# Expert feed-forward phase: resident second-layer weights, per-tile streaming of first-layer weights, and a single full-precision down projection

A Trainium2 kernel in raw Bass, reviewed for correctness before it was run.

## The reference

~~~python
import numpy as np
import jax
import jax.numpy as jnp
def _softmax(x, axis=-1):
    return jax.nn.softmax(x, axis=axis)
def _gelu(x):
    return jax.nn.gelu(x, approximate=True)
def _silu(x):
    return jax.nn.silu(x)
def _sigmoid(x):
    return jax.nn.sigmoid(x)
def _layernorm(x, axis=-1, eps=1e-05):
    m = jnp.mean(x, axis=axis, keepdims=True)
    v = jnp.var(x, axis=axis, keepdims=True)
    return (x - m) / jnp.sqrt(v + eps)
def _scatter_add(tgt, idx, src, axis=0):
    return tgt.at[idx].add(src)
def _segment_sum(src, seg, n):
    return jax.ops.segment_sum(src, seg, n)
kernel_name = 'mk_seq_preln_d1_jaxref_r4_13ca23'
def setup_inputs(seed: int=0):
    np.random.seed(seed)
    _w = jnp.asarray
    def _L0_attn_setup():
        import jax, jax.numpy as jnp
        import numpy as np
        EMBED = 256
        EXPAND = 128
        B, T = (4, 512)
        PI = 3.141592653589793
        EPS = 1e-05
        def _gla_scan(q, k, v, g):
            Bq, Tq, H, Dk = q.shape
            Dv = v.shape[-1]
            scale = Dk ** (-0.5)
            def step(S, inp):
                qt, kt, vt, gt = inp
                S = S * jnp.exp(gt)[..., None] + kt[..., None] * vt[..., None, :]
                o = jnp.einsum('bhk,bhkv->bhv', qt * scale, S)
                return (S, o)
            S0 = jnp.zeros((Bq, H, Dk, Dv), q.dtype)
            seq = tuple((jnp.moveaxis(a, 1, 0) for a in (q, k, v, g)))
            _, out = jax.lax.scan(step, S0, seq)
            return jnp.moveaxis(out, 0, 1)
        key = jax.random.key(seed)
        ks = jax.random.split(key, 8)
        std = 0.02
        return {'x': jax.random.normal(ks[0], (B, T, EMBED), jnp.float32), 'wq': jax.random.normal(ks[1], (EMBED, EMBED), jnp.float32) * std, 'wk': jax.random.normal(ks[2], (EMBED, EMBED), jnp.float32) * std, 'wv': jax.random.normal(ks[3], (EMBED, EMBED), jnp.float32) * std, 'wo': jax.random.normal(ks[4], (EMBED, EMBED), jnp.float32) * std, 'wg1': jax.random.normal(ks[5], (EMBED, EXPAND), jnp.float32) * std, 'wg2': jax.random.normal(ks[6], (EXPAND, EMBED), jnp.float32) * std, 'norm_w': jnp.ones((EMBED,), jnp.float32)}
    _L0_attn_in = _L0_attn_setup()
    def _L0_ffn_setup():
        import jax, jax.numpy as jnp
        import numpy as np
        E, D, F = (8, 256, 1024)
        B, S = (4, 512)
        def _layernorm(x, g, b, eps=1e-05):
            mu = jnp.mean(x, axis=-1, keepdims=True)
            var = jnp.var(x, axis=-1, keepdims=True)
            return (x - mu) * jax.lax.rsqrt(var + eps) * g + b
        key = jax.random.key(seed)
        ks = jax.random.split(key, 5)
        return {'input_features': jax.random.normal(ks[0], (B, S, D), jnp.float32), 'centroids': jax.random.normal(ks[1], (E, D), jnp.float32) * 0.1, 'ln_g': jnp.ones((E, D), jnp.float32), 'ln_b': jnp.zeros((E, D), jnp.float32), 'w1': jax.random.normal(ks[2], (E, F, D), jnp.float32) * (1.0 / np.sqrt(D).astype(np.float32)), 'b1': jnp.zeros((E, F), jnp.float32), 'w2': jax.random.normal(ks[3], (E, D, F), jnp.float32) * (1.0 / np.sqrt(F).astype(np.float32)), 'b2': jnp.zeros((E, D), jnp.float32)}
    _L0_ffn_in = _L0_ffn_setup()
    _d = {'L0_attn_x': _L0_attn_in['x'], 'L0_attn_wq': _L0_attn_in['wq'], 'L0_attn_wk': _L0_attn_in['wk'], 'L0_attn_wv': _L0_attn_in['wv'], 'L0_attn_wo': _L0_attn_in['wo'], 'L0_attn_wg1': _L0_attn_in['wg1'], 'L0_attn_wg2': _L0_attn_in['wg2'], 'L0_attn_norm_w': _L0_attn_in['norm_w'], 'L0_ffn_centroids': _L0_ffn_in['centroids'], 'L0_ffn_ln_g': _L0_ffn_in['ln_g'], 'L0_ffn_ln_b': _L0_ffn_in['ln_b'], 'L0_ffn_w1': _L0_ffn_in['w1'], 'L0_ffn_b1': _L0_ffn_in['b1'], 'L0_ffn_w2': _L0_ffn_in['w2'], 'L0_ffn_b2': _L0_ffn_in['b2']}
    _x0 = _d['L0_attn_x']
    _d['L0_attn_x'] = jax.random.normal(jax.random.fold_in(jax.random.key(seed), 1), (8, 512, 256), dtype=_x0.dtype)
    del _x0
    return _d
def reference(L0_attn_x, L0_attn_wq, L0_attn_wk, L0_attn_wv, L0_attn_wo, L0_attn_wg1, L0_attn_wg2, L0_attn_norm_w, L0_ffn_centroids, L0_ffn_ln_g, L0_ffn_ln_b, L0_ffn_w1, L0_ffn_b1, L0_ffn_w2, L0_ffn_b2):
    def _L0_attn_ref(x, wq, wk, wv, wo, wg1, wg2, norm_w):
        import jax, jax.numpy as jnp
        import numpy as np
        EMBED = 256
        EXPAND = 128
        B, T = (4, 512)
        PI = 3.141592653589793
        EPS = 1e-05
        def _gla_scan(q, k, v, g):
            Bq, Tq, H, Dk = q.shape
            Dv = v.shape[-1]
            scale = Dk ** (-0.5)
            def step(S, inp):
                qt, kt, vt, gt = inp
                S = S * jnp.exp(gt)[..., None] + kt[..., None] * vt[..., None, :]
                o = jnp.einsum('bhk,bhkv->bhv', qt * scale, S)
                return (S, o)
            S0 = jnp.zeros((Bq, H, Dk, Dv), q.dtype)
            seq = tuple((jnp.moveaxis(a, 1, 0) for a in (q, k, v, g)))
            _, out = jax.lax.scan(step, S0, seq)
            return jnp.moveaxis(out, 0, 1)
        Bx, Tx, E = x.shape
        d = EXPAND
        H = E // d
        q = jax.nn.silu(x @ wq)
        k = jax.nn.sigmoid(x @ wk)
        v = x @ wv
        f = 1.0 - k
        log_f = jnp.log(f)
        q4 = q.reshape(Bx, Tx, H, d)
        k4 = k.reshape(Bx, Tx, H, d)
        v4 = v.reshape(Bx, Tx, H, d)
        f4 = f.reshape(Bx, Tx, H, d)
        g4 = log_f.reshape(Bx, Tx, H, d)
        sign_f = jnp.sign(f4 - 0.5)
        theta = jnp.cumsum(sign_f, axis=1) * PI
        sin, cos = (jnp.sin(theta), jnp.cos(theta))
        qr = jnp.concatenate([q4 * cos, q4 * sin], axis=-1)
        kr = jnp.concatenate([k4 * cos, k4 * sin], axis=-1)
        g = jnp.concatenate([g4, g4], axis=-1)
        out = _gla_scan(qr, kr, v4, g)
        out = out.reshape(Bx, Tx, E)
        gate = jax.nn.sigmoid(x @ wg1 @ wg2)
        out = out * gate
        mu = jnp.mean(out, axis=-1, keepdims=True)
        var = jnp.mean(jnp.square(out - mu), axis=-1, keepdims=True)
        out = (out - mu) * jax.lax.rsqrt(var + EPS) * norm_w
        return out @ wo
    def _L0_ffn_ref(input_features, centroids, ln_g, ln_b, w1, b1, w2, b2):
        import jax, jax.numpy as jnp
        import numpy as np
        E, D, F = (8, 256, 1024)
        B, S = (4, 512)
        def _layernorm(x, g, b, eps=1e-05):
            mu = jnp.mean(x, axis=-1, keepdims=True)
            var = jnp.var(x, axis=-1, keepdims=True)
            return (x - mu) * jax.lax.rsqrt(var + eps) * g + b
        Bf, Sf, Df = input_features.shape
        x = input_features.reshape(-1, Df)
        aff = x @ centroids.T
        assign = jnp.argmax(aff, axis=1)
        order = jnp.argsort(assign)
        xs = x[order]
        es = assign[order]
        alpha = jax.nn.sigmoid(jnp.take_along_axis(aff[order], es[:, None], axis=1))
        nE = centroids.shape[0]
        y = jnp.zeros_like(xs)
        for e in range(nE):
            h = _layernorm(xs, ln_g[e], ln_b[e])
            h = jax.nn.relu(h @ w1[e].T + b1[e])
            ye = xs + h @ w2[e].T + b2[e]
            y = y + jnp.where((es == e)[:, None], ye, 0.0)
        out_sorted = alpha * y + (1.0 - alpha) * xs
        inv = jnp.argsort(order)
        return out_sorted[inv].reshape(Bf, Sf, Df)
    x = L0_attn_x
    x = x + _L0_attn_ref(_layernorm(x, axis=-1), L0_attn_wq, L0_attn_wk, L0_attn_wv, L0_attn_wo, L0_attn_wg1, L0_attn_wg2, L0_attn_norm_w)
    x = x + _L0_ffn_ref(_layernorm(x, axis=-1), L0_ffn_centroids, L0_ffn_ln_g, L0_ffn_ln_b, L0_ffn_w1, L0_ffn_b1, L0_ffn_w2, L0_ffn_b2)
    return x
_drawn_inputs = setup_inputs
def setup_inputs(seed=0):
    import zlib
    import numpy as np
    out = dict(_drawn_inputs(seed))
    spreads = {'L0_attn_norm_w': (1.0, 0.2),
     'L0_ffn_ln_g': (1.0, 0.2),
     'L0_ffn_ln_b': (0.0, 0.277),
     'L0_ffn_b1': (0.0, 0.273),
     'L0_ffn_b2': (0.0, 0.1)}
    factors = {}
    for name, (base, spread) in spreads.items():
        noise = np.random.default_rng([zlib.crc32(name.encode()), seed]).standard_normal(out[name].shape)
        drawn = base * np.exp(spread * noise) if base else spread * noise
        out[name] = jnp.asarray(drawn.astype(out[name].dtype))
    for name, factor in factors.items():
        out[name] = (out[name] * factor).astype(out[name].dtype)
    return out
~~~

## The kernel before

This version passed the check below.

Parts that the change does not touch are left out, as marked.

~~~python
from contextlib import ExitStack
from collections import namedtuple
import numpy as np
import concourse.bass as bass
from concourse import mybir
ALU = mybir.AluOpType
ACT = mybir.ActivationFunctionType
F32 = mybir.dt.float32
BF16 = mybir.dt.bfloat16
F32R = mybir.dt.float32r
I32 = mybir.dt.int32
U8 = mybir.dt.uint8
AX_X = mybir.AxisListType.X
P = 128
EPS = 1e-5
Step = namedtuple("Step", "half par of")
def before(s, n):
    v = s.par - n
    return Step(s.half + v // s.of, v % s.of, s.of)
def number(s):
    return s.half * s.of + s.par
def need(eng, sem, per, s, k):
    base = per * s.par + k + 1
    if not isinstance(s.half, int):
        eng.wait_ge(sem, s.half * (s.of * per) + base)
    elif s.of * per * s.half + base > 1:
        eng.wait_ge(sem, s.of * per * s.half + base)
def start_at_one(eng, sems):
    for s in sems:
        eng.sem_inc(s, 1)
def build_program(nc, x, wq, wk, wv, wo, wg1, wg2, norm_w, centroids_t, ln_g, ln_b, w1_t, b1, w2_t, b2, out):
    NSEQ, T, D = x.shape
    G1 = wg1.shape[1]
    E = b2.shape[0]
    F = w1_t.shape[1] // (E * (D // P))
    TJ = T // P
    DC = D // P
    H = D // P
    NCH = H * TJ
    FC = F // P
    N = NSEQ * T
    NT = N // P
    TILES = NT + E - 1
    TS = TILES + 1
    LEVELS = 7
    HALF = P // 2
    QSCALE = (2.0 * P) ** -0.5
    RW = 2 * D + 1
    SKIP = 2 * N
    SLOTS = 4
    PAIRS = NCH // 2
    LAST = (TILES - 1) // SLOTS
    assert D == 2 * P and T == 4 * P and G1 == P and NSEQ % 2 == 0 and E == 8
    rows = nc.dram_tensor("routed_rows", (N, RW), F32, kind="Internal").ap()
    ctx = ExitStack()
    with ctx:
        def sb(name, shape, dt):
            return ctx.enter_context(nc.sbuf_tensor(name, shape, dt))
        def sem(name):
            return ctx.enter_context(nc.semaphore(name))
        w1_sb = sb("w1_sb", [P, E * DC * F], F32)
        PHASE1_AB = 24576
        ARENA = 33808
        arena_at = nc.sbuf_base
        arena = sb("arena", [P, ARENA], F32)
        class Layout:
            def __init__(self, at, end):
                self.at, self.end = at, end
            def take(self, n):
                self.at += n
                assert self.at <= self.end, (self.at, self.end)
                return arena[:, self.at - n:self.at]
            def take_rounded(self, name, n):
                self.take(n)
                return nc.alloc_sbuf_tensor_at(name, [P, n], F32R, offset=arena_at + 4 * (self.at - n))[:, :]
# ... lines 76 to 99 left out
        xn2 = lay.take(TJ * D)
        xn2_t = lay.take(DC * T)
        row_sb = lay.take(TJ * RW + 4)[:, 0:TJ * RW]
        wo_sb = lay.take(DC * D)
        mask_f = xn2[:, 0:LEVELS * 2 * HALF]
        lay3 = Layout(0, PHASE1_AB)
        w2_sb = lay3.take(E * FC * D)
        w2_high = [lay3.take_rounded(f"w2_high{i}", FC * D) for i in range(2)]
        w2_low = [lay3.take_rounded(f"w2_low{i}", FC * D) for i in range(2)]
        lay3 = Layout(PHASE1_AB, ARENA)
        gathered = [lay3.take(RW + 3)[:, 0:RW] for _ in range(SLOTS)]
        h_sb = lay3.take(F)
        h_high = lay3.take_rounded("h_high", F)
        h_low = lay3.take_rounded("h_low", F)
        w1_now = lay3.take(DC * F)
        lay2 = Layout(PHASE1_AB, ARENA)
        WIDE = NT * E
        aff_max = lay2.take(NT)
        is_max = lay2.take(WIDE)
        first = lay2.take(NT)
        onehot = lay2.take(WIDE)
# ... lines 121 to 170 left out
        bank_a = [ctx.enter_context(nc.psum_tensor(f"bank_a{i}", [P, 512], F32)) for i in range(2)]
        bank_l = [ctx.enter_context(nc.psum_tensor(f"bank_l{i}", [P, 512], F32)) for i in range(2)]
        bank_b = [ctx.enter_context(nc.psum_tensor(f"bank_b{i}", [P, 512], F32)) for i in range(2)]
        bank_c = [ctx.enter_context(nc.psum_tensor(f"bank_c{i}", [P, 512], F32)) for i in range(2)]
        s_x = [sem(f"x_loaded{i}") for i in range(2)]
        s_xres = sem("xres_loaded")
        s_row_out = sem("rows_stored")
        s_wqk = sem("wqk_loaded")
        s_wvg = sem("wvg_loaded")
        s_wo_in = sem("wo_loaded")
        s_small = sem("small_loaded")
        s_w1 = sem("w1_loaded")
        s_w2 = sem("w2_loaded")
        s_b2 = sem("b2_loaded")
        s_const = sem("constants_ready")
        s_setup = sem("setup_step")
        s_held = sem("wait_held")
        s_wo = sem("wo_scaled")
# ... lines 189 to 242 left out
        s_inv = sem("inverse_done")
        s_idx = sem("indices_ready")
        s_take = sem("take_idx_ready")
        s_rows = [sem(f"rows_gathered{i}") for i in range(SLOTS)]
        s_zt = sem("z_transposed")
        s_xl = sem("xl_ready")
        s_h = sem("h_done")
        s_hb = sem("h_biased")
        s_now = sem("w1_now_ready")
        s_wh = sem("w2_high_ready")
        s_wl = [sem(f"w2_low{i}_ready") for i in range(2)]
        s_hl = sem("h_low_ready")
        s_hr = sem("h_high_ready")
        s_ye = sem("y_done")
        s_yb = sem("y_biased")
        s_yo = sem("y_ready")
        s_put = sem("put_idx_ready")
        s_out = [sem(f"rows_out{i}") for i in range(SLOTS)]
        s_mask = sem("mask_made")
        def tiles(buf, w=D):
# ... lines 263 to 272 left out
        K_EVEN, Q_EVEN, Q_ODD, K_ODD = 0, P, 2 * P, 3 * P
        PAIR = 4 * P
# ... lines 275 to 282 left out
        KEY, QUERY = (K_EVEN, K_ODD), (Q_EVEN, Q_ODD)
# ... lines 284 to 302 left out
        def seq_rows(ap, s):
            if isinstance(s.half, int):
                return ap[number(s)]
            return ap[bass.ds(number(s), 1)].squeeze(0)
        def need_apart(eng, sem, per, s, k):
            need(eng, sem, per, s, k)
            eng.sem_inc(s_held, 1)
# ... lines 310 to 313 left out
        def aff_of(c):
            if isinstance(c.half, int):
                return aff[:, number(c) * TJ * E:(number(c) + 1) * TJ * E]
            return aff[:, bass.ds(number(c) * (TJ * E), TJ * E)]
        def expert_of(t):
            if isinstance(t.half, int):
                return tile_expert[0:1, number(t):number(t) + 1]
            return tile_expert[0:1, bass.ds(number(t), 1)]
        def ones_wide():
            return ones[:, 0:1].broadcast_to([P, WIDE])
        def low_w2(eng, t, n):
            e = eng.value_load(expert_of(t), min_val=0, max_val=E - 1)
            need(eng, s_ye, 1, before(t, 2), 1)
            need(eng, s_wh, 2, t, n + 1)
            w = FC * D // 2
            eng.tensor_tensor(w2_low[t.par % 2][:, n * w:(n + 1) * w], w2_sb[:, bass.ds(e * (FC * D) + n * w, w)],
                              w2_high[t.par % 2][:, n * w:(n + 1) * w], ALU.subtract).then_inc(s_wl[n], 1)
        block = ctx.enter_context(nc.Block())
        def pipeline(eng, step):
            def at(i):
                a = Step(i // 2, i % 2, 2)
                step(a if i < NSEQ else None, before(a, 1) if 0 < i <= NSEQ else None, before(a, 2) if i > 1 else None,
                     before(a, -1) if i + 1 < NSEQ else None)
            for i in range(2):
                at(i)
# ... lines 339 to 342 left out
            for i in range(NSEQ - 2, NSEQ + 2):
                at(i)
        def rounds(eng, turn):
            for i in range(SLOTS):
                turn(Step(0, i, SLOTS))
# ... lines 348 to 350 left out
            for i in range((LAST - 1) * SLOTS, TILES):
                turn(Step(i // SLOTS, i % SLOTS, SLOTS))
        def exists(t):
            return not isinstance(t.half, int) or number(t) < TILES
        @block.sync
        def _(sp):
            sp.sem_inc(s_row_out, 16)
            sp.dma_start(tiles(x_sb[0]), x_t[0]).then_inc(s_x[0], 16)
            sp.dma_start(wk_sb.rearrange("p (c n) -> p c n", c=DC), wk.rearrange("(c p) n -> p c n", p=P)).then_inc(s_wqk, 16)
            sp.dma_start(wq_sb.rearrange("p (c n) -> p c n", c=DC), wq.rearrange("(c p) n -> p c n", p=P)).then_inc(s_wqk, 16)
            sp.dma_start(tiles(x_sb[1]), x_t[1]).then_inc(s_x[1], 16)
            sp.dma_start(wo_sb.rearrange("p (c n) -> p c n", c=DC), wo.rearrange("(c p) n -> p c n", p=P)).then_inc(s_wo_in, 16)
            sp.dma_start(norm_col[:, :], norm_w).then_inc(s_wo_in, 16)
            sp.dma_start(cent_sb[:, :], centroids_t).then_inc(s_small, 16)
            sp.dma_start(g_col[:, :], ln_g).then_inc(s_small, 16)
            sp.dma_start(b_col[:, :], ln_b).then_inc(s_small, 16)
            sp.dma_start(b1_col[:, :], b1).then_inc(s_small, 16)
            for e in range(E):
                sp.dma_start(w1_sb[:, e * DC * F:(e + 1) * DC * F], w1_t[:, e * DC * F:(e + 1) * DC * F]).then_inc(s_w1, 16)
            def step(a, b, c, nxt):
                if nxt is not None and b is not None:
                    need_apart(sp, s_xn, TJ, b, TJ)
                    sp.dma_start(tiles(x_sb[nxt.par]), seq_rows(x_t, nxt)).then_inc(s_x[nxt.par], 16)
                if b is not None:
                    need_apart(sp, s_x1, 2, b, 0)
                    sp.dma_start(tiles(x_res), seq_rows(x_t, b)).then_inc(s_xres, 16)
                if c is not None:
                    need_apart(sp, s_zn, TJ, c, TJ)
                    need_apart(sp, s_base, 1, c, 1)
                    need_apart(sp, s_alpha, 1, c, 1)
                    sp.dma_start(seq_rows(rows_t, c), tiles(row_sb, RW)).then_inc(s_row_out, 16)
                if a is None and b is not None:
                    need(sp, s_o, 2, b, 2)
                    need(sp, s_og, 2, b, 2)
                    for e in range(E):
                        w = slice(e * FC * D, (e + 1) * FC * D)
                        sp.dma_start(w2_sb[:, w], w2_t[:, w]).then_inc(s_w2, 16)
            pipeline(sp, step)
            need(sp, s_y, 2, Step(NSEQ // 2 - 1, 1, 2), 2)
            sp.wait_ge(s_row_out, 16 * NSEQ + 16)
            sp.dma_start(b2_sb, b2.rearrange("e f -> (e f)").partition_broadcast(P)).then_inc(s_b2, 16)
        @block.gpsimd
        def _(pool):
            start_at_one(pool, [*s_ve.values(), *s_rstd.values(), s_tree, s_qk, s_q0, s_base, s_take, s_put, s_wl[1]])
            made = 0
            def own(ins):
                nonlocal made
                made += 1
                ins.then_inc(s_setup, 1)
                pool.wait_ge(s_setup, made)
# ... lines 401 to 425 left out
            def norm(n, s):
                need_apart(pool, s_mom[n], TJ, s, TJ)
                pool.tensor_scalar(var_eps[n][:, :], mom[n][:, :, 1], EPS, None, ALU.add).then_inc(s_ve[n], 1)
                need(pool, s_ve[n], 1, s, 1)
                pool.tensor_tensor(rstd[n][:, :], var_eps[n][:, :], minus_half[:, :], ALU.pow).then_inc(s_rstd[n], 1)
            def step(a, b, c, nxt):
                if c is not None:
                    need(pool, s_on, TJ, c, 0)
                    norm("o", c)
                if a is not None:
# ... lines 436 to 438 left out
                    for l in range(1, LEVELS + 1):
                        if l > 1:
                            need(pool, s_tree, LEVELS, a, l - 1)
                        two = tree(dec, l - 1).rearrange("p (n two) -> p n two", two=2)
                        pool.tensor_tensor(tree(dec, l), two[:, :, 0], two[:, :, 1], ALU.mult).then_inc(s_tree, 1)
                if c is not None:
                    need(pool, s_xn2, TJ, c, 0)
                    norm("u", c)
                if a is not None:
                    need(pool, s_q, H, a, H)
                    need(pool, s_k, H, a, H)
                    need(pool, s_dz, H, a, 0)
                    pool.tensor_tensor(split_chunks(qk), split_chunks(q_raw), keys(kq[a.par]), ALU.mult).then_inc(s_qk, 1)
                    need(pool, s_o, 2, before(a, 2), 2)
                    pool.tensor_tensor(queries(kq[a.par]), q_raw.rearrange("p (m s) -> p m s", s=2 * P),
                                       tree(dec, 0).rearrange("p (m s) -> p m s", s=2 * P), ALU.mult).then_inc(s_q0, 1)
                if nxt is not None:
                    need(pool, s_xn, TJ, nxt, 0)
                    norm("x", nxt)
                if c is not None:
# ... lines 459 to 461 left out
                    pool.wait_ge(s_row_out, number(c) * 16 + 16)
                    pool.tensor_tensor(tiles(row_sb, RW)[:, :, D:2 * D], tiles(x1), tiles(xn2), ALU.add).then_inc(s_base, 1)
            norm("x", Step(0, 0, 2))
            make_masks()
            pipeline(pool, step)
            pool.wait_ge(s_aff, NSEQ + 1)
            made += 1 + 4 * LEVELS
            own(pool.iota(iota_r, pattern=[[1, P]], base=0, channel_multiplier=0, allow_small_or_imprecise_dtypes=True))
# ... lines 470 to 476 left out
            pool.wait_ge(s_row_out, 16 * NSEQ + 16)
            pool.wait_ge(s_idx, 3)
            def gather(t):
                p = t.par
                need(pool, s_yo, 1, before(t, SLOTS), 1)
                pool.tensor_copy(take_now[:, p:p + 1], column(take_idx, t)).then_inc(s_take, 1)
                need_apart(pool, s_take, 1, t, 1)
                pool.indirect_dma_start(out=gathered[p], out_offset=None, in_=rows,
                                        in_offset=bass.IndirectOffsetOnAxis(ap=take_now[:, p:p + 1], axis=0)).then_inc(s_rows[p], 16)
            def scatter(t):
                p = t.par
                if not isinstance(t.half, int) or t.half > 0:
                    pool.wait_ge(s_out[p], t.half * 16)
                pool.tensor_copy(put_now[:, p:p + 1], column(put_idx, t)).then_inc(s_put, 1)
                need_apart(pool, s_put, 1, t, 1)
                need_apart(pool, s_yo, 1, t, 1)
                pool.indirect_dma_start(out=out, out_offset=bass.IndirectOffsetOnAxis(ap=put_now[:, p:p + 1], axis=0),
                                        in_=y_out[p], in_offset=None, bounds_check=N - 1, oob_is_err=False).then_inc(s_out[p], 16)
            for p in range(SLOTS):
                gather(Step(0, p, SLOTS))
            low_w2(pool, Step(0, 0, SLOTS), 1)
            def turn(t):
                if exists(before(t, -1)):
                    low_w2(pool, before(t, -1), 1)
                if exists(before(t, -SLOTS)):
                    gather(before(t, -SLOTS))
                scatter(t)
            rounds(pool, turn)
            for p in range(SLOTS):
                pool.wait_ge(s_out[p], 16 * ((TILES - p + SLOTS - 1) // SLOTS))
        @block.scalar
        def _(act):
            start_at_one(act, [s_mix, s_xn, s_f, s_on, s_xnt, s_k, s_qs, s_g1, s_v, s_gate, s_kt, s_ont, s_xn2, s_xn2t, s_aff, s_alpha, s_zn, s_xl, s_now, s_wh, s_hr])
            act.dma_start(wg1_sb.rearrange("p (c n) -> p c n", c=DC), wg1.rearrange("(c p) n -> p c n", p=P)).then_inc(s_wvg, 16)
            act.dma_start(wv_sb.rearrange("p (c n) -> p c n", c=DC), wv.rearrange("(c p) n -> p c n", p=P)).then_inc(s_wvg, 16)
            act.dma_start(wg2_sb, wg2).then_inc(s_wvg, 16)
            def copy(dst, src):
                return act.activation(dst, src, ACT.Copy)
            def mix(b, l, h):
                need(act, s_lev, H * LEVELS, b, H * (l - 1) + h + 1 if l > 0 else 0)
                if l == 0:
                    need(act, s_k, H, b, h + 1)
                for odd in range(2):
                    if l > 0:
                        need(act, s_up, 2 * H * LEVELS, b, 2 * (H * (l - 1) + h) + odd + 1)
                    copy(mixed_to(k_mix[l % 2], h, l, odd), mixed_from(kq[b.par], h, l, odd)).then_inc(s_mix, 1)
            def normed(n, dst, src, s, j, done):
                act.activation(dst, tiles(src)[:, j], ACT.Identity, bias=shift[n][:, j:j + 1],
                               scale=rstd[n][:, j:j + 1]).then_inc(done, 1)
# ... lines 526 to 530 left out
            def xn_copy(a, i):
                need(act, s_tp, DC, a, i + 1)
                if i == 0:
                    need(act, s_gz, 2, a, 0)
                copy(xn_t[:, i * T:(i + 1) * T], bank_a[i][:, :]).then_inc(s_xnt, 1)
            def k_sigmoid(a, h):
                need(act, s_kz, H, a, h + 1)
                if h == 0:
                    need(act, s_k7, 1, before(a, 2), 1)
                act.activation(keys(kq[a.par], h), split_chunks(bank_a[h][:, :]), ACT.Sigmoid).then_inc(s_k, 1)
            def one_minus_k(a, h):
                if h == 0:
                    need(act, s_up, 2 * H * LEVELS, before(a, 2), 2 * H * LEVELS)
                need(act, s_k, H, a, h + 1)
                act.activation(split_chunks(tree(decay[a.par], 0)[:, h * T:(h + 1) * T]), keys(kq[a.par], h), ACT.Copy,
                               bias=1.0, scale=-1.0).then_inc(s_f, 1)
            def q_sigmoid(a, h):
                need(act, s_qz, H, a, h + 1)
                if h == 0:
                    need(act, s_qk, 1, a, 0)
                    need(act, s_q0, 1, a, 0)
                act.activation(q_raw[:, h * T:(h + 1) * T], bank_a[h][:, :], ACT.Sigmoid).then_inc(s_qs, 1)
            def o_norm(c, j):
                need(act, s_shift["o"], 1, c, 1)
                normed("o", tiles(o_sb)[:, j], o_sb, c, j, s_on)
            def o_copy(c, i):
                need(act, s_ot, DC, c, i + 1)
                if i == 0:
                    need(act, s_y, 2, c, 0)
                copy(o_t[:, i * T:(i + 1) * T], bank_c[i][:, :]).then_inc(s_ont, 1)
            def g1_copy(a):
                need(act, s_g1z, 1, a, 1)
                copy(g1_t, bank_a[0][:, :]).then_inc(s_g1, 1)
            def k_tok_copies(b):
                need(act, s_k7, 1, b, 1)
                need(act, s_kv, 2, b, 0)
                copy(k_tok[:, 0:512], bank_b[0][:, :]).then_inc(s_kt, 1)
                copy(k_tok[:, 512:768], bank_b[1][:, 0:256]).then_inc(s_kt, 1)
            def xn2_norm(c):
                need(act, s_shift["u"], 1, c, 1)
# ... lines 571 to 575 left out
            def xn2_copies(c):
                need(act, s_affz, 1, c, 0)
                for i in range(DC):
                    need(act, s_t2, DC, c, i + 1)
                    copy(xn2_t[:, i * T:(i + 1) * T], bank_c[i][:, :]).then_inc(s_xn2t, 1)
            def v_copy(a, i):
                if i == 0:
                    need(act, s_o, 2, before(a, 2), 2)
                need(act, s_vz, 2, a, i + 1)
                copy(v_sb[a.par][:, i * 512:(i + 1) * 512], bank_a[1 - i][:, :]).then_inc(s_v, 1)
            def gate_sigmoid(a, i):
                if i == 0:
                    need(act, s_og, 2, before(a, 2), 2)
                need(act, s_gz, 2, a, i + 1)
                act.activation(gate[a.par][:, i * 512:(i + 1) * 512], bank_a[1 - i][:, :], ACT.Sigmoid).then_inc(s_gate, 1)
            def affinities(c):
                need(act, s_affz, 1, c, 1)
                need(act, s_best, 1, c, 1)
                copy(aff_of(c), bank_c[0][:, 0:TJ * E]).then_inc(s_aff, 1)
                act.activation(tiles(row_sb, RW)[:, :, 2 * D], aff_best[:, :], ACT.Sigmoid).then_inc(s_alpha, 1)
            def zn_norm(c):
                need(act, s_shift["z"], 1, c, 1)
# ... lines 598 to 644 left out
            act.wait_ge(s_small, 64)
            act.wait_ge(s_idx, 3)
            def gains(t):
                e = act.value_load(expert_of(t), min_val=0, max_val=E - 1)
                need(act, s_zt, 1, t, 1)
                need(act, s_h, 2, before(t, 2), 2)
                for i in range(DC):
                    act.activation(xl_t[t.par % 2][:, i * P:(i + 1) * P], bank_b[0][:, i * P:(i + 1) * P], ACT.Identity,
                                   bias=b_col[:, bass.ds(e * DC + i, 1)], scale=g_col[:, bass.ds(e * DC + i, 1)]).then_inc(s_xl, 1)
            def copy_w1(t, n):
                e = act.value_load(expert_of(t), min_val=0, max_val=E - 1)
                need(act, s_h, 2, before(t, 1), n + 1)
                w = slice(n * F // 2, (n + 1) * F // 2)
                src = w1_sb[:, bass.ds(e * (DC * F), DC * F)].rearrange("p (c f) -> p c f", c=DC)
                copy(w1_now.rearrange("p (c f) -> p c f", c=DC)[:, :, w], src[:, :, w]).then_inc(s_now, 1)
            def high_w2(t, n):
                e = act.value_load(expert_of(t), min_val=0, max_val=E - 1)
                need(act, s_ye, 1, before(t, 2), 1)
                w = FC * D // 2
                copy(w2_high[t.par % 2][:, n * w:(n + 1) * w], w2_sb[:, bass.ds(e * (FC * D) + n * w, w)]).then_inc(s_wh, 1)
            def relu(t):
                need(act, s_ye, 1, t, 0)
                for i in range(2):
                    need(act, s_hb, 2, t, i + 1)
                    w = slice(i * F // 2, (i + 1) * F // 2)
                    act.activation(h_high[:, w], h_sb[:, w], ACT.Relu).then_inc(s_hr, 1)
            def turn(t):
                relu(t)
                one = before(t, -1) if exists(before(t, -1)) else None
                two = before(t, -2) if exists(before(t, -2)) else None
                if one is not None:
                    high_w2(one, 0)
                if two is not None:
                    copy_w1(two, 0)
                if one is not None:
                    high_w2(one, 1)
                if two is not None:
                    gains(two)
                    copy_w1(two, 1)
            act.wait_ge(s_w1, 16 * E)
            act.wait_ge(s_w2, 16 * E)
            act.wait_ge(s_row_out, 16 * NSEQ + 16)
            t0, t1 = Step(0, 0, SLOTS), Step(0, 1, SLOTS)
            for n in range(2):
                copy_w1(t0, n)
            gains(t0)
            gains(t1)
            for n in range(2):
                high_w2(t0, n)
            for n in range(2):
                copy_w1(t1, n)
            rounds(act, turn)
        @block.tensor
        def _(pe):
            start_at_one(pe, [s_tp, s_kz, s_qz, s_g1z, s_vz, s_gz, s_dz, s_lev, s_k7, s_kv, s_o, s_ot, s_y, s_t2, s_affz, s_zt, s_h, s_ye])
            def level(b, l, h):
                buf = kq[b.par]
                if l == 0:
                    need(pe, s_q0, 1, b, 1)
                need(pe, s_mix, 2 * H * LEVELS, b, 2 * (H * l + h + 1))
                need(pe, s_pick, 2 * LEVELS, b, 2 * max(l - 1, 0))
# ... lines 706 to 751 left out
            def diagonal(a, h):
                need(pe, s_qk, 1, a, 1)
                need(pe, s_gate, 2, a, h + 1)
                pe.matmul(bank_a[1 - h][:, :], ones[:, :], qk[:, h * T:(h + 1) * T], start=True, stop=True).then_inc(s_dz, 1)
            def k_transposes(b):
                need(pe, s_up, 2 * H * LEVELS, b, 2 * H * LEVELS)
# ... lines 758 to 776 left out
            def outputs(b, half, between=None):
                need(pe, s_pick, 2 * LEVELS, b, 2 * LEVELS)
                need(pe, s_state, 5, b, 5)
                for c in (2 * half, 2 * half + 1):
                    for h in range(H):
# ... lines 782 to 788 left out
                        if (c % 2, h) == (1, H - 1):
                            m.then_inc(s_o, 1)
                        if between is not None:
                            between(2 * (c * H + h))
# ... lines 793 to 891 left out
            pe.matmul(bank_a[0][:, 0:WIDE], not_below, onehot, start=True, stop=True)
            pe.matmul(bank_a[1][:, 0:WIDE], ones[:, :], onehot, start=True, stop=True).then_inc(s_rank, 1)
            for g in range(4):
                pe.wait_ge(s_hot, g + 3)
# ... lines 896 to 900 left out
            def z_transposes(t):
                p = t.par
                pe.wait_ge(s_rows[p], t.half * 16 + 16)
                need(pe, s_xl, DC, t, 0)
                for i in range(DC):
                    m = pe.transpose(bank_b[0][:, i * P:(i + 1) * P], gathered[p][:, i * P:(i + 1) * P], ident[:, :])
                m.then_inc(s_zt, 1)
            def up(t):
                need(pe, s_xl, DC, t, DC)
                for k in range(FC):
                    if k % 4 == 0:
                        need(pe, s_hb, 2, before(t, 1), k // 4 + 1)
                        need(pe, s_now, 2, t, k // 4 + 1)
                    for i in range(DC):
                        m = pe.matmul(bank_a[k // 4][:, k % 4 * P:(k % 4 + 1) * P], w1_now[:, i * F + k * P:i * F + (k + 1) * P],
                                      xl_t[t.par % 2][:, i * P:(i + 1) * P], start=(i == 0), stop=(i == DC - 1))
                    if k % 4 == 3:
                        m.then_inc(s_h, 1)
            def down(t):
                p = t.par % 2
                need(pe, s_yb, 1, before(t, 2), 1)
                for k in range(FC):
                    if k % 4 == 0:
                        need(pe, s_hr, 2, t, k // 4 + 1)
                        need(pe, s_hl, 2, t, k // 4 + 1)
                        need(pe, s_wh, 2, t, k // 4 + 1)
                        need(pe, s_wl[k // 4], 1, t, 1)
                    for n, (h, w) in enumerate(((h_low, w2_high), (h_high, w2_low), (h_high, w2_high))):
                        m = pe.matmul(bank_c[p][:, 0:D], h[:, k * P:(k + 1) * P], w[p][:, k * D:(k + 1) * D],
                                      start=(k == 0 and n == 0), stop=(k == FC - 1 and n == 2))
                m.then_inc(s_ye, 1)
            pe.wait_ge(s_idx, 3)
            pe.wait_ge(s_w1, 16 * E)
            z_transposes(Step(0, 0, SLOTS))
            z_transposes(Step(0, 1, SLOTS))
            up(Step(0, 0, SLOTS))
            pe.wait_ge(s_w2, 16 * E)
            def turn(t):
                if exists(before(t, -1)):
                    up(before(t, -1))
                if exists(before(t, -2)):
                    z_transposes(before(t, -2))
                down(t)
            rounds(pe, turn)
        @block.vector
        def _(dve):
            start_at_one(dve, [*s_stat.values(), *s_mom.values(), *s_shift.values(), s_f0, s_q, s_up, s_pick, s_state, s_og,
                               s_x1, s_at0, s_best, s_hb, s_wl[0], s_hl, s_yb, s_yo])
            def sums(n, src, js):
                for j in js:
                    dve.bn_stats(stat[n][:, j, :], tiles(src)[:, j]).then_inc(s_stat[n], 1)
            def moments(n, s):
                for j in range(TJ):
                    need_apart(dve, s_stat[n], TJ, s, j + 1)
                    dve.bn_aggr(mom[n][:, j, :], stat[n][:, j, :]).then_inc(s_mom[n], 1)
            def stats(n, src, s):
                sums(n, src, range(TJ))
                moments(n, s)
# ... lines 959 to 983 left out
            def attn_diagonal(a, h):
                need(dve, s_o, 2, before(a, 2), 2)
                need(dve, s_dz, H, a, h + 1)
                dve.tensor_tensor(attn_t[a.par][:, h * T:(h + 1) * T].rearrange("p (n t) -> p n t", t=P),
                                  bank_a[1 - h][:, :].rearrange("p (n t) -> p n t", t=P),
                                  ident[:, :].unsqueeze(1).broadcast_to([P, TJ, P]), ALU.mult).then_inc(s_at0, 1)
            def largest(c):
                need(dve, s_affz, 1, c, 1)
                need(dve, s_alpha, 1, c, 0)
                dve.tensor_reduce(aff_best[:, :], bank_c[0][:, 0:TJ * E].rearrange("p (j e) -> p j e", e=E), AX_X,
                                  ALU.max).then_inc(s_best, 1)
            def decays(a, h):
                need(dve, s_f, H, a, h + 1)
                f = tree(decay[a.par], 0)[:, h * T:(h + 1) * T]
                dve.scalar_tensor_tensor(out=f, in0=f, scalar=0.5, in1=f, op0=ALU.is_equal,
                                         op1=ALU.subtract).then_inc(s_f0, 1)
            def q_mult(a, h):
                need(dve, s_qs, H, a, h + 1)
                dve.tensor_tensor(q_raw[:, h * T:(h + 1) * T], bank_a[h][:, :], q_raw[:, h * T:(h + 1) * T],
                                  ALU.mult).then_inc(s_q, 1)
            def residual(c, half):
# ... lines 1005 to 1008 left out
                w = slice(half * 512, half * 512 + 512)
                dve.tensor_tensor(x1[:, w], bank_c[half][:, :], x_res[:, w], ALU.add).then_inc(s_x1, 1)
            def states(b):
                need(dve, s_kv, 2, b, 1)
# ... lines 1013 to 1025 left out
            def gating(b, i):
# ... lines 1027 to 1031 left out
                dve.scalar_tensor_tensor(out=o_sb[:, w], in0=bank_b[i][:, :], scalar=QSCALE, in1=gate[b.par][:, w],
                                         op0=ALU.mult, op1=ALU.mult).then_inc(s_og, 1)
            def step(a, b, c, nxt):
                def of(s, f, *args):
# ... lines 1036 to 1131 left out
            def over_e(ap):
                return ap.unsqueeze(2).broadcast_to([P, NT, E])
            dve.wait_ge(s_aff, NSEQ + 1)
            dve.wait_ge(s_zn, TJ * NSEQ + 1)
            dve.wait_ge(s_base, NSEQ + 1)
            own(dve.tensor_reduce(aff_max, te(aff[:, :]), AX_X, ALU.max))
            own(dve.tensor_tensor(te(is_max), te(aff[:, :]), over_e(aff_max), ALU.is_equal))
# ... lines 1139 to 1183 left out
            own(dve.tensor_reduce(texp_f, ge_f[:, 0:TS * (E - 1)].rearrange("p (s e) -> p s e", e=E - 1), AX_X, ALU.add))
            dve.tensor_copy(tile_expert[:, :], texp_f).then_inc(s_idx, 1)
            dve.wait_ge(s_inv, 1)
            own(dve.tensor_copy(slot_f[:, 0:3 * TS], bank_b[1][:, 0:3 * TS]))
            own(dve.scalar_tensor_tensor(out=slot_f[:, 3 * TS:4 * TS], in0=slot_f[:, 2 * TS:3 * TS], scalar=float(P),
                                         in1=slot_f[:, TS:2 * TS], op0=ALU.mult, op1=ALU.add))
            own(dve.tensor_scalar(slot_f[:, 0:TS], slot_f[:, 0:TS], -float(SKIP), float(SKIP), ALU.mult, ALU.add))
            dve.tensor_copy(take_idx[:, :], slot_f[:, 3 * TS:4 * TS]).then_inc(s_idx, 1)
            dve.tensor_tensor(put_idx[:, :], slot_f[:, 0:TS], slot_f[:, 3 * TS:4 * TS], ALU.add).then_inc(s_idx, 1)
            dve.wait_ge(s_idx, 3)
            dve.wait_ge(s_b2, 16)
            def bias_h(t, n):
                e = dve.value_load(expert_of(t), min_val=0, max_val=E - 1)
                need(dve, s_hl, 2, t, 0)
                need(dve, s_h, 2, t, n + 1)
                b = b1_col[:, bass.ds(e * FC + n * FC // 2, FC // 2)]
                dve.tensor_tensor(h_sb[:, n * 512:(n + 1) * 512].rearrange("p (k t) -> p k t", t=P),
                                  bank_a[n][:, :].rearrange("p (k t) -> p k t", t=P),
                                  b.unsqueeze(2).broadcast_to([P, FC // 2, P]), ALU.add).then_inc(s_hb, 1)
            def low_h(t):
                for n in range(2):
                    need(dve, s_hr, 2, t, n + 1)
                    w = slice(n * F // 2, (n + 1) * F // 2)
                    dve.scalar_tensor_tensor(out=h_low[:, w], in0=h_sb[:, w], scalar=0.0, in1=h_high[:, w],
                                             op0=ALU.max, op1=ALU.subtract).then_inc(s_hl, 1)
            def finish(t):
                p = t.par
                e = dve.value_load(expert_of(t), min_val=0, max_val=E - 1)
                need(dve, s_ye, 1, t, 1)
                need(dve, s_yo, 1, t, 0)
                dve.tensor_tensor(y_sb, bank_c[p % 2][:, 0:D], b2_sb[:, bass.ds(e * D, D)], ALU.add).then_inc(s_yb, 1)
                need(dve, s_yb, 1, t, 1)
                if not isinstance(t.half, int) or t.half > 0:
                    dve.wait_ge(s_out[p], t.half * 16)
                dve.scalar_tensor_tensor(out=y_out[p], in0=y_sb, scalar=gathered[p][:, 2 * D:2 * D + 1],
                                         in1=gathered[p][:, D:2 * D], op0=ALU.mult, op1=ALU.add).then_inc(s_yo, 1)
            def turn(t):
                one = before(t, -1) if exists(before(t, -1)) else None
                low_h(t)
                if one is not None:
                    bias_h(one, 0)
                if not isinstance(t.half, int) or number(t) > 0:
                    finish(before(t, 1))
                if one is not None:
                    bias_h(one, 1)
                    low_w2(dve, one, 0)
            for n in range(2):
                bias_h(Step(0, 0, SLOTS), n)
            low_w2(dve, Step(0, 0, SLOTS), 0)
            rounds(dve, turn)
            finish(Step(LAST, (TILES - 1) % SLOTS, SLOTS))
def kernel(**inputs):
    import concourse.bacc as bacc
    from concourse.bass_utils import run_bass_kernel_spmd
    def columns(a):
# ... lines 1239 to 1244 left out
    E, F, D = g["ffn_w1"].shape
# ... lines 1246 to 1257 left out
    args = [nc.dram_tensor(k, v.shape, mybir.dt.from_np(v.dtype), kind="ExternalInput").ap() for k, v in arrays.items()]
    shape = g["attn_x"].shape
    out = nc.dram_tensor("out", (shape[0] * shape[1], shape[2]), F32, kind="ExternalOutput").ap()
# ... lines 1261 to 1264 left out
~~~

## The change

The routed expert phase stops splitting the second-layer weights and the hidden activations into high and low rounded parts, and runs the down projection as one float32 matmul per chunk. All of `w2` is loaded once at the start into a dedicated buffer, and the PE picks the tile's expert by a register offset. The first-layer weights are no longer resident: the sync engine fetches each tile's expert slice from DRAM into one of four `w1_now` slots, several tiles ahead. This removes the copy, subtract and rounding work from the Scalar, GpSimd and Vector engines.

~~~diff
--- before.py
+++ after.py
@@ -57,9 +57,9 @@
         def sb(name, shape, dt):
             return ctx.enter_context(nc.sbuf_tensor(name, shape, dt))
         def sem(name):
             return ctx.enter_context(nc.semaphore(name))
-        w1_sb = sb("w1_sb", [P, E * DC * F], F32)
+        w2_sb = sb("w2_sb", [P, E * FC * D], F32)
         PHASE1_AB = 24576
         ARENA = 33808
         arena_at = nc.sbuf_base
         arena = sb("arena", [P, ARENA], F32)
@@ -102,17 +102,13 @@
         row_sb = lay.take(TJ * RW + 4)[:, 0:TJ * RW]
         wo_sb = lay.take(DC * D)
         mask_f = xn2[:, 0:LEVELS * 2 * HALF]
         lay3 = Layout(0, PHASE1_AB)
-        w2_sb = lay3.take(E * FC * D)
-        w2_high = [lay3.take_rounded(f"w2_high{i}", FC * D) for i in range(2)]
-        w2_low = [lay3.take_rounded(f"w2_low{i}", FC * D) for i in range(2)]
+        w1_now = [lay3.take(DC * F) for _ in range(SLOTS)]
         lay3 = Layout(PHASE1_AB, ARENA)
         gathered = [lay3.take(RW + 3)[:, 0:RW] for _ in range(SLOTS)]
         h_sb = lay3.take(F)
-        h_high = lay3.take_rounded("h_high", F)
-        h_low = lay3.take_rounded("h_low", F)
-        w1_now = lay3.take(DC * F)
+        h_act = lay3.take(F)
         lay2 = Layout(PHASE1_AB, ARENA)
         WIDE = NT * E
         aff_max = lay2.take(NT)
         is_max = lay2.take(WIDE)
@@ -178,9 +174,9 @@
         s_wqk = sem("wqk_loaded")
         s_wvg = sem("wvg_loaded")
         s_wo_in = sem("wo_loaded")
         s_small = sem("small_loaded")
-        s_w1 = sem("w1_loaded")
+        s_w1 = [sem(f"w1_loaded{i}") for i in range(SLOTS)]
         s_w2 = sem("w2_loaded")
         s_b2 = sem("b2_loaded")
         s_const = sem("constants_ready")
         s_setup = sem("setup_step")
@@ -247,13 +243,9 @@
         s_zt = sem("z_transposed")
         s_xl = sem("xl_ready")
         s_h = sem("h_done")
         s_hb = sem("h_biased")
-        s_now = sem("w1_now_ready")
-        s_wh = sem("w2_high_ready")
-        s_wl = [sem(f"w2_low{i}_ready") for i in range(2)]
-        s_hl = sem("h_low_ready")
-        s_hr = sem("h_high_ready")
+        s_hr = sem("h_ready")
         s_ye = sem("y_done")
         s_yb = sem("y_biased")
         s_yo = sem("y_ready")
         s_put = sem("put_idx_ready")
@@ -320,15 +312,8 @@
                 return tile_expert[0:1, number(t):number(t) + 1]
             return tile_expert[0:1, bass.ds(number(t), 1)]
         def ones_wide():
             return ones[:, 0:1].broadcast_to([P, WIDE])
-        def low_w2(eng, t, n):
-            e = eng.value_load(expert_of(t), min_val=0, max_val=E - 1)
-            need(eng, s_ye, 1, before(t, 2), 1)
-            need(eng, s_wh, 2, t, n + 1)
-            w = FC * D // 2
-            eng.tensor_tensor(w2_low[t.par % 2][:, n * w:(n + 1) * w], w2_sb[:, bass.ds(e * (FC * D) + n * w, w)],
-                              w2_high[t.par % 2][:, n * w:(n + 1) * w], ALU.subtract).then_inc(s_wl[n], 1)
         block = ctx.enter_context(nc.Block())
         def pipeline(eng, step):
             def at(i):
                 a = Step(i // 2, i % 2, 2)
@@ -365,9 +350,10 @@
             sp.dma_start(g_col[:, :], ln_g).then_inc(s_small, 16)
             sp.dma_start(b_col[:, :], ln_b).then_inc(s_small, 16)
             sp.dma_start(b1_col[:, :], b1).then_inc(s_small, 16)
             for e in range(E):
-                sp.dma_start(w1_sb[:, e * DC * F:(e + 1) * DC * F], w1_t[:, e * DC * F:(e + 1) * DC * F]).then_inc(s_w1, 16)
+                w = slice(e * FC * D, (e + 1) * FC * D)
+                sp.dma_start(w2_sb[:, w], w2_t[:, w]).then_inc(s_w2, 16)
             def step(a, b, c, nxt):
                 if nxt is not None and b is not None:
                     need_apart(sp, s_xn, TJ, b, TJ)
                     sp.dma_start(tiles(x_sb[nxt.par]), seq_rows(x_t, nxt)).then_inc(s_x[nxt.par], 16)
@@ -378,21 +364,22 @@
                     need_apart(sp, s_zn, TJ, c, TJ)
                     need_apart(sp, s_base, 1, c, 1)
                     need_apart(sp, s_alpha, 1, c, 1)
                     sp.dma_start(seq_rows(rows_t, c), tiles(row_sb, RW)).then_inc(s_row_out, 16)
-                if a is None and b is not None:
-                    need(sp, s_o, 2, b, 2)
-                    need(sp, s_og, 2, b, 2)
-                    for e in range(E):
-                        w = slice(e * FC * D, (e + 1) * FC * D)
-                        sp.dma_start(w2_sb[:, w], w2_t[:, w]).then_inc(s_w2, 16)
             pipeline(sp, step)
             need(sp, s_y, 2, Step(NSEQ // 2 - 1, 1, 2), 2)
             sp.wait_ge(s_row_out, 16 * NSEQ + 16)
             sp.dma_start(b2_sb, b2.rearrange("e f -> (e f)").partition_broadcast(P)).then_inc(s_b2, 16)
+            def turn(t):
+                p = t.par
+                e = sp.value_load(expert_of(t), min_val=0, max_val=E - 1)
+                need(sp, s_h, 2, before(t, SLOTS), 2)
+                sp.dma_start(w1_now[p], w1_t[:, bass.ds(e * (DC * F), DC * F)]).then_inc(s_w1[p], 16)
+            sp.wait_ge(s_idx, 3)
+            rounds(sp, turn)
         @block.gpsimd
         def _(pool):
-            start_at_one(pool, [*s_ve.values(), *s_rstd.values(), s_tree, s_qk, s_q0, s_base, s_take, s_put, s_wl[1]])
+            start_at_one(pool, [*s_ve.values(), *s_rstd.values(), s_tree, s_qk, s_q0, s_base, s_take, s_put])
             made = 0
             def own(ins):
                 nonlocal made
                 made += 1
@@ -493,21 +480,18 @@
                 pool.indirect_dma_start(out=out, out_offset=bass.IndirectOffsetOnAxis(ap=put_now[:, p:p + 1], axis=0),
                                         in_=y_out[p], in_offset=None, bounds_check=N - 1, oob_is_err=False).then_inc(s_out[p], 16)
             for p in range(SLOTS):
                 gather(Step(0, p, SLOTS))
-            low_w2(pool, Step(0, 0, SLOTS), 1)
             def turn(t):
-                if exists(before(t, -1)):
-                    low_w2(pool, before(t, -1), 1)
                 if exists(before(t, -SLOTS)):
                     gather(before(t, -SLOTS))
                 scatter(t)
             rounds(pool, turn)
             for p in range(SLOTS):
                 pool.wait_ge(s_out[p], 16 * ((TILES - p + SLOTS - 1) // SLOTS))
         @block.scalar
         def _(act):
-            start_at_one(act, [s_mix, s_xn, s_f, s_on, s_xnt, s_k, s_qs, s_g1, s_v, s_gate, s_kt, s_ont, s_xn2, s_xn2t, s_aff, s_alpha, s_zn, s_xl, s_now, s_wh, s_hr])
+            start_at_one(act, [s_mix, s_xn, s_f, s_on, s_xnt, s_k, s_qs, s_g1, s_v, s_gate, s_kt, s_ont, s_xn2, s_xn2t, s_aff, s_alpha, s_zn, s_xl, s_hr])
             act.dma_start(wg1_sb.rearrange("p (c n) -> p c n", c=DC), wg1.rearrange("(c p) n -> p c n", p=P)).then_inc(s_wvg, 16)
             act.dma_start(wv_sb.rearrange("p (c n) -> p c n", c=DC), wv.rearrange("(c p) n -> p c n", p=P)).then_inc(s_wvg, 16)
             act.dma_start(wg2_sb, wg2).then_inc(s_wvg, 16)
             def copy(dst, src):
@@ -650,50 +634,21 @@
                 need(act, s_h, 2, before(t, 2), 2)
                 for i in range(DC):
                     act.activation(xl_t[t.par % 2][:, i * P:(i + 1) * P], bank_b[0][:, i * P:(i + 1) * P], ACT.Identity,
                                    bias=b_col[:, bass.ds(e * DC + i, 1)], scale=g_col[:, bass.ds(e * DC + i, 1)]).then_inc(s_xl, 1)
-            def copy_w1(t, n):
-                e = act.value_load(expert_of(t), min_val=0, max_val=E - 1)
-                need(act, s_h, 2, before(t, 1), n + 1)
-                w = slice(n * F // 2, (n + 1) * F // 2)
-                src = w1_sb[:, bass.ds(e * (DC * F), DC * F)].rearrange("p (c f) -> p c f", c=DC)
-                copy(w1_now.rearrange("p (c f) -> p c f", c=DC)[:, :, w], src[:, :, w]).then_inc(s_now, 1)
-            def high_w2(t, n):
-                e = act.value_load(expert_of(t), min_val=0, max_val=E - 1)
-                need(act, s_ye, 1, before(t, 2), 1)
-                w = FC * D // 2
-                copy(w2_high[t.par % 2][:, n * w:(n + 1) * w], w2_sb[:, bass.ds(e * (FC * D) + n * w, w)]).then_inc(s_wh, 1)
             def relu(t):
                 need(act, s_ye, 1, t, 0)
                 for i in range(2):
                     need(act, s_hb, 2, t, i + 1)
                     w = slice(i * F // 2, (i + 1) * F // 2)
-                    act.activation(h_high[:, w], h_sb[:, w], ACT.Relu).then_inc(s_hr, 1)
+                    act.activation(h_act[:, w], h_sb[:, w], ACT.Relu).then_inc(s_hr, 1)
             def turn(t):
                 relu(t)
-                one = before(t, -1) if exists(before(t, -1)) else None
-                two = before(t, -2) if exists(before(t, -2)) else None
-                if one is not None:
-                    high_w2(one, 0)
-                if two is not None:
-                    copy_w1(two, 0)
-                if one is not None:
-                    high_w2(one, 1)
-                if two is not None:
-                    gains(two)
-                    copy_w1(two, 1)
-            act.wait_ge(s_w1, 16 * E)
-            act.wait_ge(s_w2, 16 * E)
+                if exists(before(t, -2)):
+                    gains(before(t, -2))
             act.wait_ge(s_row_out, 16 * NSEQ + 16)
-            t0, t1 = Step(0, 0, SLOTS), Step(0, 1, SLOTS)
-            for n in range(2):
-                copy_w1(t0, n)
-            gains(t0)
-            gains(t1)
-            for n in range(2):
-                high_w2(t0, n)
-            for n in range(2):
-                copy_w1(t1, n)
+            gains(Step(0, 0, SLOTS))
+            gains(Step(0, 1, SLOTS))
             rounds(act, turn)
         @block.tensor
         def _(pe):
             start_at_one(pe, [s_tp, s_kz, s_qz, s_g1z, s_vz, s_gz, s_dz, s_lev, s_k7, s_kv, s_o, s_ot, s_y, s_t2, s_affz, s_zt, s_h, s_ye])
@@ -906,32 +861,28 @@
                     m = pe.transpose(bank_b[0][:, i * P:(i + 1) * P], gathered[p][:, i * P:(i + 1) * P], ident[:, :])
                 m.then_inc(s_zt, 1)
             def up(t):
                 need(pe, s_xl, DC, t, DC)
+                pe.wait_ge(s_w1[t.par], t.half * 16 + 16)
                 for k in range(FC):
                     if k % 4 == 0:
                         need(pe, s_hb, 2, before(t, 1), k // 4 + 1)
-                        need(pe, s_now, 2, t, k // 4 + 1)
                     for i in range(DC):
-                        m = pe.matmul(bank_a[k // 4][:, k % 4 * P:(k % 4 + 1) * P], w1_now[:, i * F + k * P:i * F + (k + 1) * P],
+                        m = pe.matmul(bank_a[k // 4][:, k % 4 * P:(k % 4 + 1) * P], w1_now[t.par][:, i * F + k * P:i * F + (k + 1) * P],
                                       xl_t[t.par % 2][:, i * P:(i + 1) * P], start=(i == 0), stop=(i == DC - 1))
                     if k % 4 == 3:
                         m.then_inc(s_h, 1)
             def down(t):
                 p = t.par % 2
+                e = pe.value_load(expert_of(t), min_val=0, max_val=E - 1)
                 need(pe, s_yb, 1, before(t, 2), 1)
                 for k in range(FC):
                     if k % 4 == 0:
                         need(pe, s_hr, 2, t, k // 4 + 1)
-                        need(pe, s_hl, 2, t, k // 4 + 1)
-                        need(pe, s_wh, 2, t, k // 4 + 1)
-                        need(pe, s_wl[k // 4], 1, t, 1)
-                    for n, (h, w) in enumerate(((h_low, w2_high), (h_high, w2_low), (h_high, w2_high))):
-                        m = pe.matmul(bank_c[p][:, 0:D], h[:, k * P:(k + 1) * P], w[p][:, k * D:(k + 1) * D],
-                                      start=(k == 0 and n == 0), stop=(k == FC - 1 and n == 2))
+                    m = pe.matmul(bank_c[p][:, 0:D], h_act[:, k * P:(k + 1) * P], w2_sb[:, bass.ds(e * (FC * D) + k * D, D)],
+                                  start=(k == 0), stop=(k == FC - 1))
                 m.then_inc(s_ye, 1)
             pe.wait_ge(s_idx, 3)
-            pe.wait_ge(s_w1, 16 * E)
             z_transposes(Step(0, 0, SLOTS))
             z_transposes(Step(0, 1, SLOTS))
             up(Step(0, 0, SLOTS))
             pe.wait_ge(s_w2, 16 * E)
@@ -944,9 +895,9 @@
             rounds(pe, turn)
         @block.vector
         def _(dve):
             start_at_one(dve, [*s_stat.values(), *s_mom.values(), *s_shift.values(), s_f0, s_q, s_up, s_pick, s_state, s_og,
-                               s_x1, s_at0, s_best, s_hb, s_wl[0], s_hl, s_yb, s_yo])
+                               s_x1, s_at0, s_best, s_hb, s_yb, s_yo])
             def sums(n, src, js):
                 for j in js:
                     dve.bn_stats(stat[n][:, j, :], tiles(src)[:, j]).then_inc(s_stat[n], 1)
             def moments(n, s):
@@ -1193,20 +1144,14 @@
             dve.wait_ge(s_idx, 3)
             dve.wait_ge(s_b2, 16)
             def bias_h(t, n):
                 e = dve.value_load(expert_of(t), min_val=0, max_val=E - 1)
-                need(dve, s_hl, 2, t, 0)
+                need(dve, s_hr, 2, t, 0)
                 need(dve, s_h, 2, t, n + 1)
                 b = b1_col[:, bass.ds(e * FC + n * FC // 2, FC // 2)]
                 dve.tensor_tensor(h_sb[:, n * 512:(n + 1) * 512].rearrange("p (k t) -> p k t", t=P),
                                   bank_a[n][:, :].rearrange("p (k t) -> p k t", t=P),
                                   b.unsqueeze(2).broadcast_to([P, FC // 2, P]), ALU.add).then_inc(s_hb, 1)
-            def low_h(t):
-                for n in range(2):
-                    need(dve, s_hr, 2, t, n + 1)
-                    w = slice(n * F // 2, (n + 1) * F // 2)
-                    dve.scalar_tensor_tensor(out=h_low[:, w], in0=h_sb[:, w], scalar=0.0, in1=h_high[:, w],
-                                             op0=ALU.max, op1=ALU.subtract).then_inc(s_hl, 1)
             def finish(t):
                 p = t.par
                 e = dve.value_load(expert_of(t), min_val=0, max_val=E - 1)
                 need(dve, s_ye, 1, t, 1)
@@ -1218,19 +1163,16 @@
                 dve.scalar_tensor_tensor(out=y_out[p], in0=y_sb, scalar=gathered[p][:, 2 * D:2 * D + 1],
                                          in1=gathered[p][:, D:2 * D], op0=ALU.mult, op1=ALU.add).then_inc(s_yo, 1)
             def turn(t):
                 one = before(t, -1) if exists(before(t, -1)) else None
-                low_h(t)
                 if one is not None:
                     bias_h(one, 0)
                 if not isinstance(t.half, int) or number(t) > 0:
                     finish(before(t, 1))
                 if one is not None:
                     bias_h(one, 1)
-                    low_w2(dve, one, 0)
             for n in range(2):
                 bias_h(Step(0, 0, SLOTS), n)
-            low_w2(dve, Step(0, 0, SLOTS), 0)
             rounds(dve, turn)
             finish(Step(LAST, (TILES - 1) % SLOTS, SLOTS))
 def kernel(**inputs):
     import concourse.bacc as bacc
~~~

## The check

The check is the build for the chip, then a run in the instruction-level simulator with its race detector on. The run must end, and the outputs must be finite and agree with the reference within bounds. The ways it can end:

A. it passes
B. a data race: two accesses to the same memory (SBUF, PSUM or DRAM) that nothing orders, a PSUM bank conflict among them
C. a semaphore race: a wait that different increments can meet, or an increment or clear that is not ordered with a wait and can change what the wait sees
D. deadlock or hang: instructions wait on each other for ever, whether the build finds the cycle, the simulator stops, or the run times out
E. NaN or inf turns up in an output or on the way
F. wrong values: finite, but they differ from the reference by more than the check allows
G. a read of memory that was never written or still holds another tile's data, or an access out of bounds
H. the build refuses the kernel: no space, an operand or instruction that the hardware rules do not allow, or a check of the builder such as low-precision accumulation
I. the chip stops the program with an error

## The review, before the run

**Streamed `w1_now` slots.** SP writes slot p by DMA and the PE reads it in `up`.
- RAW: `pe.wait_ge(s_w1[t.par], t.half * 16 + 16)`. The semaphore is per slot and starts at 0, and each use adds 16, so use number `half` needs 16·(half+1).
- WAR: `need(sp, s_h, 2, before(t, SLOTS), 2)`. For tile 4 the target is 0·8+0+3 = 3. `s_h` starts at one and gains two per tile, so 3 means tile 0's last up matmul has finished. For tiles 0–3 the static value is at most 2·3+3−8 = 1, so no wait is emitted.
- Only one DMA per slot semaphore is in flight. The next is issued only after `s_h`, which the PE raises after its own `s_w1` wait. The Trainium skill's DMA page warns about in-flight transfers sharing a completion count; that does not arise here.

**Alias of slots with phase 1.** The slots take arena columns 0–8191, where `w2_sb` used to be loaded behind `s_o` and `s_og`. SP now writes there after `s_y`, all `s_row_out` and `s_idx` 3. These follow `s_o` and `s_og` through gating, normalisation, transpose, output projection and row store. Routing buffers start at `PHASE1_AB`, so they do not overlap.

**Resident `w2_sb`.** It is 8·8·256 = 16384 columns, the same as the old `w1_sb`, so SBUF use does not grow. The eight DMAs total 128 and `pe.wait_ge(s_w2, 16 * E)` precedes every `down`. The index `e * (FC * D) + k * D` matches the old layout, and the largest end is 16384.

**`h_act`.** It sits exactly where `h_high` was. `need(act, s_ye, 1, t, 0)` protects it from `down(t-1)`; `need(pe, s_hr, 2, t, k // 4 + 1)` orders the read.

**`h_sb`.** `need(dve, s_hr, 2, t, 0)` requires 2t+1, so both relu halves of t−1 have finished reading. `s_hr` is still in the `start_at_one` list.

**PSUM.** `bank_a` is freed by `s_hb`, `bank_b[0]` by `s_xl` and `bank_c[p]` by `s_yb` of t−2. There is one accumulation group per `bank_c` half: start at k=0, stop at k=7.

**Expert index reads.** SP and PE both call `value_load` after `wait_ge(s_idx, 3)`, and `s_idx` receives exactly three increments. `b1_col` and the gains remain covered by `act.wait_ge(s_small, 64)` and the chain `s_xl`, `s_h`.

**Deadlock.** PE runs up(t+1), z(t+2), down(t). ACT runs relu(t), gains(t+2). DVE runs bias(t+1,0), finish(t−1), bias(t+1,1). Taking t=0 to 2, z(4) needs gather(4), hence finish(0), hence down(0), which is already issued. SP depends only on up(t−4). With 39 tiles, the rounds cover 0–3, a loop, then 32–38. No cycle appears.

**Numerics.** Float32 times float32 replaces three rounded products, so accuracy should not worsen. `up` already uses float32 operands in this form.

**Removed names.** Every visible use of `s_now`, `s_wh`, `s_wl`, `s_hl`, `low_w2` and the scalar `s_w1` is gone. Semaphores fall by two overall.

**Least trusted place.** In SP's new `turn`, a register-valued `need(sp, s_h, ...)` is followed by `sp.dma_start`. Every earlier DMA behind a loop-dependent wait uses `need_apart`, which puts a `sem_inc` between wait and DMA; plain `need` was used on SP only with constant counts. If a register wait cannot ride on a DMA instruction, the build would refuse this one. The address arithmetic for `e * (DC * F)` probably sits between the two, but no visible line proves it. Second is the PE's register-offset moving operand, a form seen only on other engines before. Third is any buffer in the omitted lines still taken from `lay3`, which would have moved down.

Chances: A 59%, B 6%, C 3%, D 6%, E 1%, F 3%, G 2%, H 19%, I 1%.

Forecast: A

## The result

The version passed the check. It also gave the right result on a Trainium2 chip.

## Why

The version passed the simulator check and gave the right result on the chip. What follows is why the riskiest places hold by the code shown.

**Streamed first-layer weights.** Slot p of `w1_now` is written by an SP DMA and read by the PE. The read is held by `pe.wait_ge(s_w1[t.par], t.half * 16 + 16)`; each slot has its own semaphore, starting at 0, with 16 per load. The rewrite is held by `need(sp, s_h, 2, before(t, SLOTS), 2)`. For tile 4 that asks for 3, and `s_h` starts at one and gains two per tile, so it reaches 3 when tile 0's last up matmul completes. For tiles 0 to 3 the target is at most 1 and no wait is emitted. A last argument of 1 instead of 2 would have let the load overwrite weights that the second half of `up` still reads.

The PE raises `s_h` only after its own wait on `s_w1`. So two loads of one slot are never in flight together, and `t.half * 16 + 16` cannot be met by a mixture of the two. One semaphore shared by the four slots would have lost that.

**Memory taken over from phase 1.** The four slots fill arena columns 0 to 8191. SP reaches its first slot load after the `s_y` wait, `sp.wait_ge(s_row_out, 16 * NSEQ + 16)` and `sp.wait_ge(s_idx, 3)`. DVE raises `s_idx` only after waiting for `s_aff`, `s_zn` and `s_base` of all sequences. The routing buffers start at `PHASE1_AB` = 24576, above the slots. The old load of `w2_sb` into these columns waited for `s_o` and `s_og`, which points to phase 1 data living there; the layout lines themselves are left out.

**Second-layer weights.** `w2_sb` now has memory of its own, 8·8·256 = 16384 columns, the same as the old `w1_sb`. It can therefore be loaded at the start with no wait. Its eight loads make 128, and `pe.wait_ge(s_w2, 16 * E)` stands before the first `down`. The largest slice, e = 7 and k = 7, ends at column 16384.

**Activations.** `low_h` was the last reader of `h_sb`, so `bias_h` used to wait on `s_hl`. With `low_h` gone, the last reader is `relu`, and the wait became `need(dve, s_hr, 2, t, 0)`, that is 2t + 1, which `relu(t-1)` reaches with its second half. Dropping that wait would have raced. Keeping `s_hl` and that wait on it, with `low_h` no longer there to raise it, would have hung. `h_act` is protected from `down(t-1)` by `need(act, s_ye, 1, t, 0)`.

**Down projection.** One group per tile opens at k = 0 and closes at k = 7. Reuse of `bank_c[p]` waits on `s_yb` of tile t−2. The PE reads the expert number only after `pe.wait_ge(s_idx, 3)`.

**Numerics.** Three products of rounded parts became one float32 product. `up` already used a plain float32 weight tile; the register offset on the moving operand is new on the PE in the lines shown. The passes show that the result stays within bounds; no error figure is shown.

**Not settled.** The pass shows that a register-valued `need` directly before SP's DMA is accepted here. It does not show why other places use `need_apart`. The allocations of `b2_sb`, `xl_t`, `y_sb` and `y_out` are left out, so their safety rests on the passed check, not on a line that can be quoted. The slips described above were not run.

## On a chip

The Trainium skill's page "DMA: Bandwidth & Descriptors" reports stale reads on trn2 when two transfers in flight share a semaphore. Here each `w1_now` slot has its own semaphore and one load in flight, by the code, and the chip run gave the right result. How often it was run there is not shown.

## The review in hindsight

The forecast was right. The step that decided it was the count on the streamed slots: "For tile 4 the target is 0·8+0+3 = 3", joined to the remark that "The next is issued only after `s_h`, which the PE raises after its own `s_w1` wait". Together these close the overwrite of a slot and the mixing of two loads on one semaphore. The `h_sb` step also found that the wait covers both halves of `relu`, the new last reader.

The largest doubt, a register-valued `need` straight before SP's DMA, was fairly marked as unproven by any visible line; the build accepted it.

One step was looser than it could have been. The paragraph on phase 1 aliasing names a chain "through gating, normalisation, transpose, output projection and row store" without quoting lines. `dve.wait_ge(s_base, NSEQ + 1)` and its neighbours, which stand before the `s_idx` increments, would have tied it to the code.

## What to carry to other kernels

When a change removes a pipeline stage, find the new last reader of each buffer that stage read, and check that the writer's wait covers that reader with the right count. Where several readers remain that nothing orders among themselves, check the wait for each. When resident data becomes a ring of streamed slots, work out the first reuse with real numbers, and give each slot its own completion semaphore, as the DMA page of the Trainium skill asks. When two buffers exchange places in memory, check again what each load must now wait for.
